# A change to a kernel

A Trainium2 kernel in raw Bass. Each change is traced through the code before it is run; then its result is given, and at the end why.

## The inputs

From the reference program:

~~~python
kernel_name = 'mk_adaln_d1_jaxref_r4_270ce2'
~~~

The reference program's inputs, by name, type and shape:

~~~text
L0_attn_x: float32 [16, 512, 256]
L0_attn_Wq: float32 [256, 256]
L0_attn_bq: float32 [256]
L0_attn_Wk: float32 [256, 256]
L0_attn_bk: float32 [256]
L0_attn_Wv: float32 [256, 256]
L0_attn_bv: float32 [256]
L0_attn_Wpos: float32 [256, 256]
L0_attn_bpos: float32 [256]
L0_attn_Wo: float32 [256, 256]
L0_attn_bo: float32 [256]
L0_ffn_router_w: float32 [16, 256]
L0_ffn_router_b: float32 [16]
L0_ffn_w1: float32 [1024, 256]
L0_ffn_b1: float32 [1024]
L0_ffn_w2: float32 [256, 1024]
L0_ffn_b2: float32 [256]
L0_c: float32 [16, 256]
L0_wmod: float32 [256, 1536]
~~~

## The kernel

This version passes the check below. Parts that the changes do not touch are left out, as marked.

~~~python
import numpy as np
import concourse.bass as bass
from concourse import mybir
f32 = mybir.dt.float32
f16 = mybir.dt.float16
bf16 = mybir.dt.bfloat16
ALU = mybir.AluOpType
ACT = mybir.ActivationFunctionType
AX = mybir.AxisListType
P = 128
B, T, D, H = 16, 512, 256, 16
DH = D // H
F = 1024
NBLK, TOPK = 16, 4
KD = D // P
NT = T // P
FT = F // P
R, S = 8, 64
G, BG = 4, 4
EW = T + S - 1
RW = 2 * T
WS = 16.0
W2S = 64.0
SOFT = 1.0 / (WS * WS * DH ** 0.5)
# ... lines 25 to 34 stand in the diff
    def __init__(self, eng, sem, base=0):
        self.eng, self.sem, self.base, self.n = eng, sem, base, 0
    def __call__(self, ins):
        self.n += 1
        ins.then_inc(self.sem, 1)
        self.eng.wait_ge(self.sem, self.base + self.n)
        return ins
def load_positions(sp, scr, dst, h, done):
    for r in range(R):
# ... lines 44 to 49 stand in the diff
    stats = sb("stats", [P, 2, NT, 6], f32)
    mv = sb("mv", [P, 2, NT, 2], f32)
    vare = sb("vare", [P, 2, NT], f32)
    rstd = sb("rstd", [P, 2, NT], f32)
# ... lines 54 to 57 left out
    w_full = sb("w_full", [P, KD, 3 * D], f32)
    w_hi = sb("w_hi", [P, KD, 3 * D], f16)
    w_lo = sb("w_lo", [P, KD, 3 * D], f16)
    wpos = sb("wpos", [P, KD, D], f32)
    wpos_hi = sb("wpos_hi", [P, KD, D], f16)
    wpos_lo = sb("wpos_lo", [P, KD, D], f16)
# ... lines 64 to 82 left out
    c_in, small_in = sem("c_in"), sem("small_in1")
# ... lines 84 to 95 left out
    whi_ready = sem("whi_ready")
    wlo_ready = sem("wlo_ready")
    poslo_ready = sem("poslo_ready")
# ... lines 99 to 111 left out
    v_ready = sem("v_ready")
# ... lines 113 to 119 left out
    passage = sem("passage")
# ... lines 121 to 123 left out
    x4 = io["x"].rearrange("b (t p) d -> b p t d", p=P)
    def load_x(eng, b, par):
        eng.dma_start(x_in[:, par], x4[bass.ds(b, 1)].rearrange("o p t d -> p (o t) d"))\
            .then_inc(x_loaded[par], 16)
    def store_rows(eng, b, par, hl, m):
        src, hs = (qk_hi, qk_lo)[hl], slice(m * H // KD, (m + 1) * H // KD)
        eng.dma_start(scr["qk"][hl, hs, bass.ds(b, 1)].rearrange("h o d i -> h (o d) i"), src[:, par, m])\
            .then_inc(out_done[par], 16)
    by_scalar = ((0, 2), (0, 3))
    with nc.Block() as block:
        @block.sync
        def _(sp):
            def store_qk(b, par):
                one = bass.ds(b, 1)
                for m in range(2 * KD):
                    sp.wait_ge(qklo_ready, 2 * KD * b + m + 1)
                    for hl, src in enumerate((qk_hi, qk_lo)):
                        if m < KD:
                            sp.dma_start(scr["q_split"][hl, :, m * P:(m + 1) * P, one, :]
# ... lines 143 to 146 left out
            kp = lambda ap: ap.rearrange("(k p) n -> p k n", p=P)
            sp.dma_start(ident[:, :], io["ident"]).then_inc(small_in, 16)
            load_x(sp, 0, 0)
            for n, w in enumerate(("wq", "wk", "wv")):
                sp.dma_start(w_full[:, :, n * D:(n + 1) * D], kp(io[w])).then_inc(w_in, 16)
            with nc.allow_non_contiguous_dma(reason="biases, 256 elements each"):
                for n, w in enumerate(("bq", "bk", "bpos")):
                    sp.dma_start(bias[:, n], io[w].rearrange("(k p) -> p k", p=P)).then_inc(small_in, 16)
            load_x(sp, 1, 1)
            for n, w in enumerate(("bo", "b2")):
                sp.dma_start(bob2[:, n], io[w].rearrange("(a n) -> a n", a=1).to_broadcast([B, D]))\
                    .then_inc(gates_in, 16)
            sp.dma_start(keep["bv"][:, :], io["bv2"]).then_inc(gates_in, 16)
# ... lines 160 to 162 left out
            for hl, part in enumerate((e_hi, e_lo)):
                for k in range(KD):
                    dst = scr["e"][hl, k * H // KD:(k + 1) * H // KD]
                    sp.dma_start(dst.rearrange("h d y -> (h d) y"), part[:, k]).then_inc(e_stored, 16)
            sp.wait_ge(e_stored, 16 * 2 * KD)
            for hp in (0, 1):
                load_positions(sp, scr, keep["e_shift"][hp], hp, keep["e_in"][hp])
            sp.wait_ge(rows_ready, 1)
            sp.dma_start(scr["rows"], rows[:, :, :]).then_inc(misc_done, 16)
# ... lines 172 to 178 left out
        def _(act):
            kp = lambda ap: ap.rearrange("(k p) n -> p k n", p=P)
            act.dma_start(cT[:, :, :], kp(io["cT"])).then_inc(c_in, 16)
            for n in range(3):
                cols = slice(2 * n * D, 2 * (n + 1) * D)
                act.dma_start(wmod[:, :, cols], kp(io["wmod"])[:, :, cols]).then_inc(wmod_in[n], 16)
                if n == 0:
                    act.dma_start(wpos[:, :, :], kp(io["wpos"])).then_inc(pos_in, 16)
            act.dma_start(enc[:, :, :, :], io["enc"]).then_inc(pos_in, 16)
            act.wait_ge(c_in, 16)
            nc.scalar.activation(c_e[:, :, :], cT[:, :, :], ACT.Exp, scale=-1.0).then_inc(e_neg, 1)
            def norm_out(b, par):
                act.wait_ge(t_ready, b + 1)
                for k in range(KD):
                    last_ = nc.scalar.activation(h_full[:, par, k], t_ps[:, k], ACT.Identity,
                                                 bias=mods[:, KD * SA + k, bass.ds(b, 1)],
                                                 scale=mods[:, KD * CA + k, bass.ds(b, 1)])
                last_.then_inc(h_ready, 1)
            def qkv_out(i, par):
# ... lines 198 to 203 left out
                for j in range(2):
                    act.wait_ge(v_ready, 2 * b + j + 1)
                    nc.scalar.copy(v_all[:, bass.ds(NT * b + 2 * j, 2), :], v_ps[:, j]).then_inc(v_stored, 1)
# ... lines 207 to 211 left out
            nc.scalar.mul(wpos_hi[:, :, :], wpos[:, :, :], WS).then_inc(whi_ready, 1)
            act.wait_ge(w_in, 48)
            nc.scalar.mul(w_hi[:, :, :], w_full[:, :, :], WS).then_inc(whi_ready, 1)
# ... lines 215 to 217 left out
            for par in (0, 1):
                act.sem_inc(out_done[par], 16 * OUTS)
# ... lines 220 to 240 left out
        def _(pool):
# ... lines 242 to 246 left out
            def low(b, par):
                pool.wait_ge(hi_ready, b + 1)
                nc.gpsimd.tensor_tensor(h_lo[:, par], h_full[:, par], h_hi[:, par], ALU.subtract)\
# ... lines 250 to 255 left out
        def _(dve):
            own = Chain(dve, dve_own)
            def norm(i, par):
# ... lines 259 to 263 left out
                alone(dve, passage)
# ... lines 265 to 269 left out
                for t in range(NT):
                    last_ = nc.vector.tensor_scalar(xn[:, par, t], x_in[:, par, t], mv[:, par, t, 0:1],
                                                    rstd[:, par, t:t + 1], ALU.subtract, ALU.mult)
# ... lines 273 to 276 left out
            def qk_low(b, par):
                for m in range(2 * KD):
                    dve.wait_ge(qkhi_ready, 2 * KD * b + m + 1)
                    nc.vector.scalar_tensor_tensor(out=qk_lo[:, par, m], in0=qk_ps[:, m],
                                                   scalar=bias[:, m // KD, m % KD:m % KD + 1],
                                                   in1=qk_hi[:, par, m], op0=ALU.add, op1=ALU.subtract)\
                        .then_inc(qklo_ready, 1)
            dve.wait_ge(e_neg, 1)
            own(nc.vector.tensor_scalar(c_r[:, :, :], c_e[:, :, :], 1.0, None, ALU.add))
            own(nc.vector.reciprocal(c_e[:, :, :], c_r[:, :, :]))
            nc.vector.tensor_tensor(silu[:, :, :], cT[:, :, :], c_e[:, :, :], ALU.mult).then_inc(silu_ready, 1)
            norm(0, 0)
            dve.wait_ge(small_in, 16 * NSMALL)
            nc.vector.tensor_scalar(bias[:, :, :], bias[:, :, :], WS, None, ALU.mult).then_inc(bias_ready, 1)
            dve.wait_ge(bias_ready, 1)
            first = qk_ps[:, 3, 0:2 * KD * B].rearrange("p (m b) -> p m b", b=B)
            dve.wait_ge(mods_ps, 1)
            own(nc.vector.tensor_copy(mods[:, KD * SA:KD * SA + KD], first[:, KD * SA:KD * SA + KD]))
# ... lines 295 to 306 stand in the diff
            own(nc.vector.tensor_copy(mods[:, KD * GA:], v_ps[:, 1].rearrange("p a n -> p (a n)")[:, 0:4 * KD * B]
                                      .rearrange("p (m b) -> p m b", b=B)))
            nc.vector.tensor_copy(g_row[:, :, :], v_ps[0:B, 0]).then_inc(gates_out, 1)
            for n in range(2 * KD):
                dve.wait_ge(ehi_ready, n + 1)
                nc.vector.scalar_tensor_tensor(out=e_lo[:, n // 2, (n % 2) * T:(n % 2) * T + T], in0=qk_ps[:, n],
                                               scalar=bias[:, 2, n // 2:n // 2 + 1],
                                               in1=e_hi[:, n // 2, (n % 2) * T:(n % 2) * T + T],
                                               op0=ALU.add, op1=ALU.subtract).then_inc(elo_ready, 1)
            own(nc.vector.tensor_scalar(mods[:, KD * CB:KD * CB + KD], mods[:, KD * CB:KD * CB + KD],
                                        1.0, None, ALU.add))
            dve.wait_ge(gates_in, 48)
            own(nc.vector.tensor_scalar(g_sign[:, :, :], g_row[:, :, :], 0.0, 2.0, ALU.is_ge, ALU.mult))
            own(nc.vector.tensor_scalar(g_sign[:, :, :], g_sign[:, :, :], -1.0, None, ALU.add))
            own(nc.vector.tensor_tensor(g_row[:, :, :], g_row[:, :, :], g_sign[:, :, :], ALU.mult))
            own(nc.vector.tensor_scalar(g_row[:, :, :], g_row[:, :, :], 0.25, None, ALU.max))
            own(nc.vector.tensor_tensor(g_row[:, :, :], g_row[:, :, :], g_sign[:, :, :], ALU.mult))
            own(nc.vector.tensor_scalar(rows[:, 1], g_row[:, 0], 1.0 / WS, None, ALU.mult))
            own(nc.vector.tensor_tensor(rows[:, 0], g_row[:, 0], bob2[:, 0], ALU.mult))
            own(nc.vector.tensor_scalar(rows[:, 2], g_row[:, 1], 1.0 / W2S, None, ALU.mult))
            nc.vector.tensor_tensor(rows[:, 3], g_row[:, 1], bob2[:, 1], ALU.mult).then_inc(rows_ready, 1)
# ... lines 328 to 337 left out
        def _(pe):
# ... lines 339 to 345 left out
            def qkv(b, par, first=False):
                pe.wait_ge(lo_ready, b + 1)
                parts = [(hi, w) for hi, w in ((h_hi, w_hi), (h_lo, w_hi), (h_hi, w_lo))]
# ... lines 349 to 360 left out
                for t in range(NT):
# ... lines 362 to 369 left out
                    if t % 2:
                        last_.then_inc(v_ready, 1)
# ... lines 372 to 380 left out
            pe.wait_ge(small_in, 16 * NSMALL)
# ... lines 382 to 391 left out
            pe.wait_ge(poslo_ready, 1)
            for n in range(2 * KD):
# ... lines 394 to 396 left out
                for k in range(KD):
                    for w, e in ((wpos_hi, 0), (wpos_lo, 0), (wpos_hi, 1)):
# ... lines 399 to 403 left out
            pe.wait_ge(wlo_ready, 1)
# ... lines 405 to 421 left out
def attend(nc, io, scr, keep, sb, pb, sem):
    v_all, ident = keep["v_all"], keep["ident"]
    NS = 4
    CH = 16
    NCH = S // CH
    q_rep = [sb(f"q_rep{i}", [P, G, T], f16) for i in (0, 1)]
    q_shift = [sb(f"q_shift{i}", [P, 2, B, S], f16) for i in (0, 1)]
    k_rep = [sb(f"k_rep{i}", [P, 2, G, T], f16) for i in (0, 1)]
# ... lines 430 to 432 left out
    stat_k = sb("stat_k", [P, NS, G, BG, R], f16)
    stat_e = sb("stat_e", [P, NS, 2, B, R], f16)
    neg_max = sb("neg_max", [P, NS], f32)
    shift = sb("shift", [P, NS], f32)
    probs = sb("probs", [P, NS, T], f32)
# ... lines 438 to 443 stand in the diff
    masks_in = sem("masks_in")
    head_in = [sem("head_in0"), sem("head_in1")]
    stat_ready = sem("stat_ready")
# ... lines 447 to 450 left out
    t_ready = [sem("t_ready0"), sem("t_ready1")]
    t_out = [sem("t_out0"), sem("t_out1")]
    v_ready = sem("v_ready2")
# ... lines 454 to 460 stand in the diff
    SET = 3
    with nc.Block() as block:
        @block.sync
        def _(sp):
            sp.dma_start(mask_b[:, :, :], io["mask_b"]).then_inc(masks_in, 16)
            sp.dma_start(mask_r[:, :], io["mask_r"]).then_inc(masks_in, 16)
            def load_head(h, hp):
                rows = bass.ds(h * DH, DH)
                def inc(dst, src):
                    sp.dma_start(dst, src).then_inc(head_in[hp], 16)
                one = bass.ds(h, 1)
                half = BG * DH
                for hl in (0, 1):
                    inc(q_shift[hp][:, hl],
                        scr["q_split"][hl, :, rows, :, :].rearrange("r d b s -> r d (b s)"))
                    inc(q_rep[hp][half * hl:half * hl + half],
                        scr["qk"][hl, one].rearrange("o (g b) d i -> (o b d) g i", g=G))
                    for twice in (0, 1):
                        inc(k_rep[hp][half * twice:half * twice + half, hl],
                            scr["qk"][hl, bass.ds(h + H, 1)].rearrange("o (g b) d i -> (o b d) g i", g=G))
            def store_out(h):
# ... lines 482 to 487 stand in the diff
                for hp in (0, 1):
# ... lines 489 to 505 stand in the diff
                pool.wait_ge(s_ready, n + 1)
                q = q_rep[hp].rearrange("p g (r s) -> p g r s", r=R)[:, :, :, bass.ds(step, 1)]
                q = q.rearrange("p g r s -> p g (r s)").unsqueeze(2).to_broadcast([P, G, BG, R])
                m = mask_b[:, :, :].unsqueeze(1).to_broadcast([P, G, BG, R])
                nc.gpsimd.tensor_tensor(stat_k[:, u], q, m, ALU.mult).then_inc(stat_ready, 1)
                q = q_shift[hp][:, :, :, bass.ds(step, 1)].rearrange("p l b s -> p (l b) s")
                m = mask_r[:, :].unsqueeze(1).to_broadcast([P, 2 * B, R])
                nc.gpsimd.tensor_tensor(stat_e[:, u].rearrange("p l b r -> p (l b) r"),
                                        q.to_broadcast([P, 2 * B, R]), m, ALU.mult).then_inc(stat_ready, 1)
            with pool.Fori(0, H // 2) as hh:
                for hp in (0, 1):
                    pool.wait_ge(head_in[hp], 16 * LOADS * (hh + 1))
                    alone(pool, passage_pool)
                    with pool.Fori(0, S // NS) as k:
                        for u in range(NS):
                            stage(hh, hp, NS * k + u, hh * (2 * S) + (S * hp + u) + k * NS, u)
        @block.scalar
        def _(act):
            act.sem_inc(exp_done, NS)
            act.sem_inc(t_out[0], HC)
            act.sem_inc(o_ready, 1)
            def exp(n, u):
                act.wait_ge(shift_ready, n + 1)
                nc.scalar.activation(probs[:, u], s_ps[:, u], ACT.Exp, bias=shift[:, u:u + 1], scale=SOFT)\
                    .then_inc(exp_done, 1)
            def out_even(m, cp, q):
                act.wait_ge(t_ready[0], m + 1)
                nc.scalar.copy(probs_t[cp][:, :, :, bass.ds(q, 1)].rearrange("p j c q -> p j (c q)"),
                               t_ps[:, 0].rearrange("p (j c) -> p j c", j=NT)).then_inc(t_out[0], 1)
            def out_pv(step, at):
                act.wait_ge(pv_done, step + 1)
                nc.scalar.copy(o_acc[:, :, :, bass.ds(at, CH)],
                               o_ps[:, :, :].rearrange("p g (r s) -> p g r s", r=R)).then_inc(o_ready, 1)
            with act.Fori(0, H // 2) as hh:
                for hp in (0, 1):
                    with act.Fori(0, NCH // 2) as cc:
                        for cp in (0, 1):
                            chunk = hh * (2 * NCH) + (NCH * hp + cp) + cc * 2
# ... lines 544 to 552 left out
                            if cp:
                                act.wait_ge(o_stored, 16 * G * (hh * 2 + hp + 1))
                                out_pv(chunk, cc * (2 * CH))
                            else:
                                out_pv(chunk, (NCH - 1) * CH - cc * (2 * CH))
            act.wait_ge(o_stored, 16 * G * H)
            out_pv(LAST, (NCH - 1) * CH)
        @block.vector
        def _(dve):
            dve.sem_inc(t_out[1], HC)
            nc.vector.memset(v_head[:, :, :], WS).then_inc(v_ready, 1)
            def row_max(n, u):
# ... lines 565 to 568 left out
                nc.vector.tensor_scalar(shift[:, u:u + 1], neg_max[:, u:u + 1], SOFT, None, ALU.mult)\
                    .then_inc(shift_ready, 1)
            def out_odd(m, cp, q):
                dve.wait_ge(t_ready[1], m + 1)
                nc.vector.tensor_copy(probs_t[cp][:, :, :, bass.ds(q, 1)].rearrange("p j c q -> p j (c q)"),
                                      t_ps[:, 1].rearrange("p (j c) -> p j c", j=NT)).then_inc(t_out[1], 1)
            with dve.Fori(0, H // 2) as hh:
                for hp in (0, 1):
                    with dve.Fori(0, NCH // 2) as cc:
                        for cp in (0, 1):
                            chunk = hh * (2 * NCH) + (NCH * hp + cp) + cc * 2
                            if cp:
                                dve.wait_ge(pv_done, chunk)
                                nc.vector.tensor_copy(v_head[:, :, 0:DH],
                                                      v_all[:, :, bass.ds((hh * 2 + hp) * DH, DH)])\
                                    .then_inc(v_ready, 1)
# ... lines 585 to 588 left out
                            with dve.Fori(1, CH // NS) as k:
                                n, m = chunk * CH + k * NS, chunk * HC + k * 2
                                row_max(n, 0)
                                out_odd(m - 1, cp, NS * k - 1)
                                for u in range(1, NS):
# ... lines 594 to 599 stand in the diff
                pe.wait_ge(exp_done, n + 1)
                pe.wait_ge(stat_ready, n * 2 + 2)
                for i, (ql, el) in enumerate(((0, 0), (1, 0), (0, 1))):
                    nc.tensor.matmul(s_ps[:, u], stat_e[:, u, ql], e_shift[hp][:, el, bass.ds(at, T)],
                                     start=(i == 0), stop=False, skip_group_check=True)
                for kl in (0, 1):
                    for g in range(G):
                        last_ = nc.tensor.matmul(s_ps[32 * g:32 * g + 32, u], stat_k[:, u, g], k_rep[hp][:, kl, g],
# ... lines 608 to 617 left out
            def values(step, buf, copies):
                for par in (0, 1):
                    pe.wait_ge(t_out[par], step * HC + HC)
                pe.wait_ge(v_ready, copies)
                pe.wait_ge(o_ready, step + 1)
                for g in range(G):
                    for j in range(NT):
                        for b in range(BG):
                            bb = g * BG + b
                            last_ = nc.tensor.matmul(o_ps[32 * b:32 * b + 32, g], v_head[:, bb * NT + j],
                                                     probs_t[buf][:, j, bb * R:(bb + 1) * R, :],
                                                     start=(j == 0), stop=(j == NT - 1), skip_group_check=True)
                last_.then_inc(pv_done, 1)
            with pe.Fori(0, H // 2) as hh:
                for hp in (0, 1):
                    pe.wait_ge(head_in[hp], 16 * LOADS * (hh + 1))
                    pe.wait_ge(e_in[hp], 16 * R * (hh + 1))
                    alone(pe, passage_pe)
                    with pe.Fori(0, NCH // 2) as cc:
                        for cp in (0, 1):
                            chunk = hh * (2 * NCH) + (NCH * hp + cp) + cc * 2
                            at = cc * (-2 * CH) + (S - 1 - CH * cp)
                            def steps(k):
                                n, m = chunk * CH + k * NS, chunk * HC + k * 2
                                scores(hp, n, at + k * -NS, 0)
                                if k > 0:
                                    turn(n - 1, m - 1, 3)
                                scores(hp, n + 1, at + k * -NS - 1, 1)
                                scores(hp, n + 2, at + k * -NS - 2, 2)
                                turn(n, m, 0)
                                scores(hp, n + 3, at + k * -NS - 3, 3)
# ... lines 649 to 652 left out
                            values(chunk, 1 - cp, hh * NCH + (hp * (NCH // 2) + SET + cp) + cc)
                            turn(chunk * CH + (CH - 1), chunk * HC + (HC - 1), 3)
            values(LAST, 1, LAST // 2 + SET)
def ffn(nc, io, scr, keep, sb, pb, sem, out):
    mods, ident, bv = keep["mods"], keep["ident"], keep["bv"]
    NR = 8
    wo_full = sb("wo_full", [P, KD, D], f32)
    w1_full = sb("w1_full", [P, KD, F], f32)
    w2_full = sb("w2_full", [P, FT, D], f32)
    wo_hi, wo_lo = sb("wo_hi", [P, KD, D], f16), sb("wo_lo", [P, KD, D], f16)
    w1_hi, w1_lo = sb("w1_hi", [P, KD, F], f16), sb("w1_lo", [P, KD, F], f16)
    w2_hi, w2_lo = sb("w2_hi", [P, FT, D], f16), sb("w2_lo", [P, FT, D], f16)
    wr_full = sb("wr_full", [P, KD, NBLK], f32)
    wr_hi, wr_lo = sb("wr_hi", [P, KD, NBLK], f16), sb("wr_lo", [P, KD, NBLK], f16)
    b1 = sb("b1", [P, FT], f32)
    rb = sb("rb", [P, NBLK], f32)
# ... lines 669 to 675 stand in the diff
    ga_bo = sb("ga_bo", [P, 2, D], f32)
    gates = sb("gates", [P, 2, 3, D], f32)
    o_hi, o_lo = sb("o_hi", [P, KD, T], f16), sb("o_lo", [P, KD, T], f16)
# ... lines 679 to 700 left out
    y = sb("y", [P, 2, NT, D], f32)
    a_ps = pb("a_ps", [P, 2 * T], f32)
    l_ps = pb("l_ps", [P, NT, NBLK], f32)
# ... lines 704 to 714 stand in the diff
    y_out = [sem("f_y_out0"), sem("f_y_out1")]
    rlo_ready = [sem("f_rlo_ready0"), sem("f_rlo_ready1")]
    NB_IN = 6
    NOWN = 17
    last = B - 1
    with nc.Block() as block:
        @block.sync
# ... lines 722 to 738 stand in the diff
            def load_ahead(b, par):
# ... lines 740 to 760 stand in the diff
                    store(bb * 2 + par, par)
                    load_gates(bb * 2 + par + 2, par)
            for par in (0, 1):
                store(B - 2 + par, par)
            for par in (0, 1):
                sp.wait_ge(y_out[par], 16 * (B // 2) + 16)
        @block.scalar
        def _(act):
# ... lines 769 to 783 stand in the diff
                    last_ = nc.scalar.activation(o_hi[:, k], pv[:, par, k], ACT.Identity, bias=bv[:, k:k + 1])
                last_.then_inc(s["ohi_ready"], 1)
            def norm_out(b):
                act.wait_ge(s["t_ready"], b + 1)
                for k in range(KD):
                    last_ = nc.scalar.activation(h_full[:, k], a_ps[:, k * T:(k + 1) * T], ACT.Identity,
                                                 bias=mods[:, KD * SB + k, bass.ds(b, 1)],
                                                 scale=mods[:, KD * CB + k, bass.ds(b, 1)])
                last_.then_inc(s["h_ready"], 1)
            def router_exp(b):
                act.wait_ge(s["le_in"], b + 1)
                nc.scalar.activation(lg[:, 1], lg[:, 0], ACT.Exp).then_inc(s["le_out"], 1)
# ... lines 796 to 798 left out
            def relus(b, ms):
                for m in ms:
                    act.wait_ge(s["r_ready"], b * FT + m + 1)
                    act.wait_ge(rlo_ready[m % 2], (b + 1) * (FT // 2))
                    nc.scalar.activation(r_full[:, m % NR], r_ps[:, m % 2], ACT.Relu, bias=b1[:, m:m + 1],
                                         scale=1.0 / WS).then_inc(s["relu_ready"], 1)
                    nc.scalar.activation(r_hi[:, m], r_ps[:, m % 2], ACT.Relu, bias=b1[:, m:m + 1],
                                         scale=1.0 / WS).then_inc(s["relu_ready"], 1)
# ... lines 807 to 818 stand in the diff
            with act.Fori(0, B // 2 - 1) as bb:
                for par in (0, 1):
                    body(bb * 2 + par, par)
# ... lines 822 to 824 left out
        def _(pool):
            nc.gpsimd.memset(half[:, :], -0.5).then_inc(s["half_set"], 1)
            pool.sem_inc(rlo_ready[0], FT // 2)
            pool.wait_ge(s["half_set"], 1)
            def add_bo(b, par, i):
                pool.wait_ge(b_in[par], 16 * NB_IN * (i + 1))
                nc.gpsimd.tensor_tensor(x_bo[:, :, :], x_in[:, par],
                                        ga_bo[:, par].unsqueeze(1).to_broadcast([P, NT, D]), ALU.add)\
# ... lines 833 to 836 left out
            def add_b2(b, par):
                nc.gpsimd.tensor_tensor(x2_b2[:, par], x2[:, :, :],
                                        gates[:, par, 2].unsqueeze(1).to_broadcast([P, NT, D]), ALU.add)\
                    .then_inc(s["xb2_ready"], 1)
            def relu_low(b, ms):
                for m in ms:
                    pool.wait_ge(s["relu_ready"], b * (2 * FT) + 2 * m + 2)
                    nc.gpsimd.tensor_tensor(r_lo[:, m], r_full[:, m % NR], r_hi[:, m], ALU.subtract)\
# ... lines 845 to 857 left out
                for par in (0, 1):
                    body(bb * 2 + par, par, bb)
            body(B - 2, 0, 0, ahead=False)
# ... lines 861 to 878 stand in the diff
                dve.wait_ge(s["ohi_ready"], b + 1)
                for k in range(KD):
                    last_ = nc.vector.scalar_tensor_tensor(out=o_lo[:, k], in0=pv[:, par, k], scalar=bv[:, k:k + 1],
                                                           in1=o_hi[:, k], op0=ALU.add, op1=ALU.subtract)
                last_.then_inc(s["olo_ready"], 1)
            def residual_norm(b, par, i):
                own = Chain(dve, s["own"], base=b * NOWN)
                dve.wait_ge(g_in[par], 16 * (i + 1))
                dve.wait_ge(s["wo_ready"], b + 1)
                own(nc.vector.tensor_tensor(x2[:, :, :], a_ps[:, :].rearrange("p (t d) -> p t d", t=NT),
                                            gates[:, par, 0].unsqueeze(1).to_broadcast([P, NT, D]), ALU.mult))
                dve.wait_ge(s["xbo_ready"], b + 1)
                own(nc.vector.tensor_tensor(x2[:, :, :], x2[:, :, :], x_bo[:, :, :], ALU.add))
# ... lines 892 to 894 left out
                alone(dve, s["passage"])
# ... lines 896 to 900 left out
                for t in range(NT):
                    last_ = nc.vector.tensor_scalar(xn[:, t], x2[:, t], mv[:, t, 0:1], rstd[:, t:t + 1],
                                                    ALU.subtract, ALU.mult)
                last_.then_inc(s["xn_ready"], 1)
                return own
            def high(b):
# ... lines 907 to 909 left out
                nc.vector.tensor_tensor(h_lo[:, :, :], h_full[:, :, :], h_hi[:, :, :], ALU.subtract)\
                    .then_inc(s["lo_ready"], 1)
            def choose(b, own):
                wide = lambda ap: ap.unsqueeze(2).to_broadcast([P, NT, NBLK])
                z, e, p = lg[:, 0], lg[:, 1], lg[:, 2]
                dve.wait_ge(s["lg_ready"], b + 1)
                own(nc.vector.scalar_tensor_tensor(out=p, in0=l_ps[:, :, :], scalar=1.0 / WS,
                                                   in1=rb[:, :].unsqueeze(1).to_broadcast([P, NT, NBLK]),
                                                   op0=ALU.mult, op1=ALU.add))
                own(nc.vector.tensor_reduce(red[:, 0], p, AX.X, ALU.max))
                nc.vector.tensor_tensor(z, p, wide(red[:, 0]), ALU.subtract).then_inc(s["le_in"], 1)
                dve.wait_ge(s["le_out"], b + 1)
                own(nc.vector.tensor_reduce(red[:, 1], e, AX.X, ALU.add))
                own(nc.vector.reciprocal(red[:, 2], red[:, 1]))
                own(nc.vector.tensor_tensor(p, e, wide(red[:, 2]), ALU.mult))
                alone(dve, s["passage"])
                for t in range(NT):
                    nc.vector.max(top8[:, t], p[:, t]).then_inc(s["max_ready"], 1)
                dve.wait_ge(s["max_ready"], NT * (b + 1))
                least = top8[:, :, TOPK - 1:TOPK].to_broadcast([P, NT, NBLK])
                own(nc.vector.tensor_tensor(above[:, :, :], p, least, ALU.is_gt))
                own(nc.vector.tensor_tensor(ties[:, :, NBLK:], p, least, ALU.is_equal))
                own(nc.vector.tensor_reduce(red[:, 3], above[:, :, :], AX.X, ALU.add))
                src, dst = ties, run_a
                for d in (1, 2, 4, 8):
                    own(nc.vector.tensor_tensor(dst[:, :, NBLK:], src[:, :, NBLK:], src[:, :, NBLK - d:2 * NBLK - d],
                                                ALU.add))
                    src, dst = dst, run_b if dst is run_a else run_a
                own(nc.vector.tensor_tensor(keep_m[:, :, :], src[:, :, NBLK:], wide(red[:, 3]), ALU.add))
                own(nc.vector.scalar_tensor_tensor(out=keep_m[:, :, :], in0=keep_m[:, :, :], scalar=TOPK + 0.5,
                                                   in1=ties[:, :, NBLK:], op0=ALU.is_le, op1=ALU.mult))
                own(nc.vector.tensor_tensor(keep_m[:, :, :], keep_m[:, :, :], above[:, :, :], ALU.add))
                assert own.n == NOWN, own.n
                nc.vector.tensor_scalar(off[:, :, :], keep_m[:, :, :], -1.0, OFF, ALU.add, ALU.mult)\
                    .then_inc(s["off_ready"], 1)
            def relu_low(b, ms):
                for m in ms:
                    dve.wait_ge(s["relu_ready"], b * (2 * FT) + 2 * m + 2)
                    nc.vector.tensor_tensor(r_lo[:, m], r_full[:, m % NR], r_hi[:, m], ALU.subtract)\
                        .then_inc(rlo_ready[1], 1)
            def finish(b, par, i):
                dve.wait_ge(y_out[par], 16 * (i + 1))
                dve.wait_ge(s["f_ready"], b + 1)
                nc.vector.tensor_tensor(y[:, par], f_ps[:, :, :],
                                        gates[:, par, 1].unsqueeze(1).to_broadcast([P, NT, D]), ALU.mult)\
                    .then_inc(s["scaled"], 1)
                dve.wait_ge(s["scaled"], b + 1)
                dve.wait_ge(s["xb2_ready"], b + 1)
                nc.vector.tensor_tensor(y[:, par], y[:, par], x2_b2[:, par], ALU.add).then_inc(s["y_ready"], 1)
            def body(b, par, i, i_next, ahead=True):
                dve.wait_ge(s["xb2_ready"], b + 1)
# ... lines 961 to 982 stand in the diff
            body(B - 2, 0, B // 2 - 1, B // 2 - 1, ahead=False)
            relu_low(last, (1, 3, 5, 7))
            finish(last, 1, B // 2 - 1)
        @block.tensor
        def _(pe):
            def parts(a_hi, a_lo, b_hi, b_lo):
                return (a_hi, b_hi), (a_lo, b_hi), (a_hi, b_lo)
            def project_out(b):
                pe.wait_ge(s["olo_ready"], b + 1)
                for t in range(NT):
                    n = 0
                    for k in range(KD):
                        for o, w in parts(o_hi, o_lo, wo_hi, wo_lo):
# ... lines 996 to 1006 left out
            def logits(b):
                pe.wait_ge(s["lo_ready"], b + 1)
                for t in range(NT):
                    n = 0
                    for k in range(KD):
                        for h, w in parts(h_hi, h_lo, wr_hi, wr_lo):
# ... lines 1013 to 1021 left out
            def hidden(b, ms, first=False):
                for m in ms:
                    if not (first and m < 2):
                        pe.wait_ge(s["relu_ready"], b * (2 * FT) + 2 * m - 2)
                    cols = slice(m * P, (m + 1) * P)
                    n = 0
                    for k in range(KD):
                        for w, h in ((w1_hi, h_hi), (w1_hi, h_lo), (w1_lo, h_hi)):
# ... lines 1030 to 1035 left out
            def down(b, ts):
                for t in ts:
                    n = 0
                    for k in range(FT):
                        if t == 0:
                            pe.wait_ge(rlo_ready[k % 2], b * (FT // 2) + (k // 2 + 1 + FT // 2))
                        for r, w in parts(r_hi, r_lo, w2_hi, w2_lo):
# ... lines 1043 to 1045 left out
                if NT - 1 in ts:
                    last_.then_inc(s["f_ready"], 1)
            def body(b, first=False):
# ... lines 1049 to 1051 left out
                turn(b + 1)
                if not first:
                    pe.wait_ge(s["y_ready"], b)
# ... lines 1055 to 1066 stand in the diff
                for par in (0, 1):
                    body(bb * 2 + par)
            body(B - 2)
            turn_mask(last)
            hidden(last, range(0, FT))
            pe.wait_ge(s["y_ready"], last)
            down(last, range(0, NT))
def program(nc, io, out):
    scr = {
        "qk": nc.dram_tensor("qk_scratch", [2, 2 * H, B, DH, T], f16, kind="Internal").ap(),
# ... lines 1077 to 1083 stand in the diff
    def tools(ctx):
        return (lambda n, sh, dt: ctx.enter_context(nc.sbuf_tensor(n, sh, dt)),
                lambda n, sh, dt: ctx.enter_context(nc.psum_tensor(n, sh, dt)),
                lambda n: ctx.enter_context(nc.semaphore(n)))
    with ExitStack() as whole:
        sb = tools(whole)[0]
# ... lines 1090 to 1096 left out
        with ExitStack() as values:
            keep["v_all"] = tools(values)[0]("v_all", [P, B * NT, D], f32)
            for part in (project, attend):
                with ExitStack() as ctx:
                    part(nc, io, scr, keep, *tools(ctx))
        with ExitStack() as ctx:
            ffn(nc, io, scr, keep, *tools(ctx), out)
def kernel(**inputs):
# ... lines 1105 to 1117 left out
    mask_b = np.zeros((2, BG, DH, BG, R), np.float16)
    for b in range(BG):
        mask_b[:, b, :, b, :] = 1
    mask_r = np.zeros((R, DH, R), np.float16)
# ... lines 1122 to 1126 left out
    arrays = {
        "x": a["x"], "cT": a["c"].T, "wmod": a["wmod"], "ident": np.eye(P, dtype=np.float32),
        "wq": a["Wq"], "wk": a["Wk"], "wv": a["Wv"], "wpos": a["Wpos"], "enc": encT,
        "bq": a["bq"], "bk": a["bk"], "bpos": a["bpos"], "bo": a["bo"], "b2": a["b2"],
        "bv2": a["bv"].reshape(KD, P).T, "wo": a["Wo"], "rwT": a["router_w"].T, "rb": a["router_b"],
        "w1T": a["w1"].T, "b1_2": a["b1"].reshape(FT, P).T, "w2T": a["w2"].T,
# ... lines 1133 to 1137 left out
    io = {k: nc.dram_tensor("in_" + k, v.shape, mybir.dt.from_np(v.dtype), kind="ExternalInput").ap()
          for k, v in arrays.items()}
    out = nc.dram_tensor("out_x", (B, T, D), f32, kind="ExternalOutput").ap()
    program(nc, io, out)
    r = run_bass_kernel_spmd(nc, [{"in_" + k: v for k, v in arrays.items()}], core_ids=[0])
    return r.results[0]["out_x"]
~~~

## The check

Each version is built for the chip and then run in the instruction-level simulator with its race detector on. The run must end, and the outputs must be finite and agree with the reference within bounds. A version can fail by a data race, a semaphore race, a deadlock, NaN or inf, wrong values, a read of memory that it has not written, or a refusal by the build. The simulator fills memory that was never written with NaN and refuses most reads of bytes that still belong to an earlier tile.

## Change 1, to the kernel above

~~~diff
--- before.py
+++ after.py
@@ -25,10 +25,8 @@
 EPS = 1e-5
 OFF = float(2 ** 60)
 SA, CA, GA, SB, CB, GB = range(6)
-def split_weight(dve, chain, hi, lo, full, scale):
-    chain(dve.tensor_scalar(full, full, scale, None, ALU.mult))
-    chain(dve.tensor_copy(hi, full))
-    return chain(dve.tensor_tensor(lo, full, hi, ALU.subtract))
+def low_part(dve, lo, hi, full, scale):
+    return dve.scalar_tensor_tensor(out=lo, in0=full, scalar=scale, in1=hi, op0=ALU.mult, op1=ALU.subtract)
 def alone(eng, passage):
     eng.sem_inc(passage, 1)
 class Chain:
@@ -44,6 +42,10 @@
         at = T - S - S * r
         sp.dma_start(dst[r * DH:(r + 1) * DH, :, 0:EW],
                      scr["e"][:, bass.ds(h, 1), :, at:at + EW].rearrange("l o d y -> (o d) l y")).then_inc(done, 16)
+def spread_sums(sp, scr, name, h, sums, store):
+    a = scr["o"][bass.ds(h, 1), DH] if name == "o" else scr["inv"][bass.ds(h, 1)]
+    a = a.rearrange("o b (c i) -> (o b c) i", i=B * T // P)
+    return sp.dma_start(a, sums[:, :]) if store else sp.dma_start(sums[:, :], a)
 def project(nc, io, scr, keep, sb, pb, sem):
     v_all, mods, ident = keep["v_all"], keep["mods"], keep["ident"]
     x_in = sb("x_in", [P, 2, NT, D], f32)
@@ -295,12 +297,9 @@
             nc.vector.tensor_scalar(mods[:, KD * CA:KD * CA + KD], first[:, KD * CA:KD * CA + KD],
                                     1.0, None, ALU.add).then_inc(mods_ready, 1)
             dve.wait_ge(whi_ready, 1)
-            nc.vector.scalar_tensor_tensor(out=wpos_lo[:, :, :], in0=wpos[:, :, :], scalar=WS,
-                                           in1=wpos_hi[:, :, :], op0=ALU.mult, op1=ALU.subtract)\
-                .then_inc(poslo_ready, 1)
+            low_part(nc.vector, wpos_lo[:, :, :], wpos_hi[:, :, :], wpos[:, :, :], WS).then_inc(poslo_ready, 1)
             dve.wait_ge(whi_ready, 2)
-            nc.vector.scalar_tensor_tensor(out=w_lo[:, :, :], in0=w_full[:, :, :], scalar=WS, in1=w_hi[:, :, :],
-                                           op0=ALU.mult, op1=ALU.subtract).then_inc(wlo_ready, 1)
+            low_part(nc.vector, w_lo[:, :, :], w_hi[:, :, :], w_full[:, :, :], WS).then_inc(wlo_ready, 1)
             high(0, 0)
             norm(0, 1)
             dve.wait_ge(mods_ps, 2)
@@ -438,6 +437,7 @@
     probs_t = [sb(f"probs_t{i}", [P, NT, B * R, CH], f32) for i in (0, 1)]
     v_head = sb("v_head", [P, B * NT, 2 * DH], f32)
     o_acc = sb("o_acc", [P, G, R, S], f32)
+    head_sums = sb("head_sums", [P, B * T // P], f32)
     s_ps = pb("s_ps", [P, NS, T], f32)
     t_ps = pb("t_ps2", [P, 2, T], f32)
     o_ps = pb("o_ps", [P, G, P], f32)
@@ -454,7 +454,8 @@
     pv_done = sem("pv_done")
     o_ready = sem("o_ready")
     o_stored = sem("o_stored")
-    passage_pe, passage_pool = sem("passage_pe"), sem("passage_pool")
+    sums_in, inv_ready, inv_stored = sem("sums_in"), sem("inv_ready"), sem("inv_stored")
+    passage_pe, passage_pool, passage_sp = sem("passage_pe"), sem("passage_pool"), sem("passage_sp")
     LOADS = 8
     HC = CH // 2
     LAST = H * NCH
@@ -482,6 +483,15 @@
                 for g in range(G):
                     dst = scr["o"][bass.ds(h, 1), :, g * BG:(g + 1) * BG, :].rearrange("o m b i -> b (o m) i")
                     sp.dma_start(dst, o_acc[:, g]).then_inc(o_stored, 16)
+            def load_sums(h):
+                sp.wait_ge(o_stored, 16 * G * (h + 1))
+                alone(sp, passage_sp)
+                spread_sums(sp, scr, "o", h, head_sums, False).then_inc(sums_in, 16)
+            def store_inv(h):
+                sp.wait_ge(inv_ready, h + 1)
+                alone(sp, passage_sp)
+                spread_sums(sp, scr, "inv", h, head_sums, True).then_inc(inv_stored, 16)
+            sp.sem_inc(inv_stored, 16)
             load_head(0, 0)
             load_head(1, 1)
             with sp.Fori(0, H // 2 - 1) as hh:
@@ -489,17 +499,27 @@
                     h = 2 * hh + hp
                     sp.wait_ge(o_ready, NCH * h + 2)
                     store_out(h)
+                    sp.wait_ge(inv_stored, 16 * h + 16)
+                    alone(sp, passage_sp)
+                    load_sums(h)
                     sp.wait_ge(s_ready, S * (h + 1) + NS)
                     load_head(h + 2, hp)
                     load_positions(sp, scr, e_shift[hp], h + 2, e_in[hp])
-            for h in (H - 2, H - 1, H):
+                    store_inv(h)
+            for h in (H - 2, H - 1):
                 sp.wait_ge(o_ready, NCH * h + 2)
                 store_out(h)
+                sp.wait_ge(inv_stored, 16 * h + 16)
+                load_sums(h)
+                store_inv(h)
+            sp.wait_ge(o_ready, NCH * H + 2)
+            store_out(H)
+            sp.wait_ge(inv_stored, 16 * H + 16)
             sp.wait_ge(o_stored, 16 * G * (H + 1))
         @block.gpsimd
         def _(pool):
-            nc.gpsimd.memset(probs_t[1][:, :, :, :], 0.0).then_inc(v_ready, 1)
-            nc.gpsimd.memset(o_acc[:, :, :, :], 0.0).then_inc(v_ready, 1)
+            nc.gpsimd.memset(probs_t[1][:, :, :, :], 1.0).then_inc(v_ready, 1)
+            nc.gpsimd.memset(o_acc[:, :, :, :], 1.0).then_inc(v_ready, 1)
             pool.sem_inc(s_ready, NS)
             pool.wait_ge(masks_in, 32)
             def stage(hh, hp, step, n, u):
@@ -594,6 +614,8 @@
                                     row_max(n + u, u)
                                 out_odd(m, cp, NS * k + 1)
                             out_odd(chunk * HC + (HC - 1), cp, CH - 1)
+                    dve.wait_ge(sums_in, 16 * (hh * 2 + hp + 1))
+                    nc.vector.reciprocal(head_sums[:, :], head_sums[:, :]).then_inc(inv_ready, 1)
         @block.tensor
         def _(pe):
             def scores(hp, n, at, u):
@@ -669,7 +691,7 @@
     ident_b = sb("ident_b", [P, P], bf16)
     spread = sb("spread", [NBLK, F], bf16)
     half = sb("half3", [P, NT], f32)
-    sums = sb("sums", [P, B * T * H // P], f32)
+    sums = sb("sums", [P, B * T // P], f32)
     x_in = sb("x_in3", [P, 2, NT, D], f32)
     pv = sb("pv", [P, 2, KD, T], f32)
     inv = sb("inv", [P, 2, KD, T], f32)
@@ -704,11 +726,11 @@
     m_ps = pb("m_ps", [NBLK, T], bf16)
     r_ps = pb("r_ps", [P, 2, T], f32)
     f_ps = pb("f_ps", [P, NT, D], f32)
-    names = ("sums_in", "sums_out", "inv_ready", "w_in0", "w_in1", "w_in2", "w_in3", "small_in", "w_split", "own",
+    names = ("sums_in", "sums_out", "inv_ready", "w_in0", "w_in1", "w_in2", "small_in", "w_split", "whi_ready", "own",
              "half_set", "pv_scaled", "ohi_ready", "olo_ready", "xbo_ready", "wo_ready", "x2_ready", "stats_ready", "aggr_ready", "max_ready",
              "vare_ready", "rstd_ready", "xb2_ready", "xn_ready", "t_ready", "h_ready", "hi_ready", "lo_ready",
              "lg_ready", "le_in", "le_out", "off_ready", "offt_ps", "offt_ready", "r_ready", "relu_ready",
-             "f_ready", "y_ready", "setup_own", "passage", "scaled")
+             "f_ready", "y_ready", "zeros_set", "passage", "scaled")
     s = {n: sem("f_" + n) for n in names}
     b_in = [sem("f_b_in0"), sem("f_b_in1")]
     g_in = [sem("f_g_in0"), sem("f_g_in1")]
@@ -722,17 +744,20 @@
         def _(sp):
             x4 = io["x"].rearrange("b (t p) d -> b p t d", p=P)
             out4 = out.rearrange("b (t p) d -> b p t d", p=P)
+            def halves(k):
+                return slice(1 + k * H // KD, 1 + (k + 1) * H // KD)
+            def load_inv(b, par):
+                for k in range(KD):
+                    sp.dma_start(inv[:, par, k], scr["inv"][halves(k), bass.ds(b, 1), :]
+                                 .to_broadcast([H // KD, DH, T])).then_inc(b_in[par], 16)
             def load(b, par):
                 def inc(dst, src):
                     sp.dma_start(dst, src).then_inc(b_in[par], 16)
                 one = bass.ds(b, 1)
+                for k in range(KD):
+                    inc(pv[:, par, k], scr["o"][halves(k), 0:DH, one, :].rearrange("h d o i -> h d (o i)"))
                 inc(x_in[:, par], x4[one].rearrange("o p t d -> p (o t) d"))
                 inc(ga_bo[:, par], scr["rows"][one, 0, :].to_broadcast([P, D]))
-                for k in range(KD):
-                    hs = slice(1 + k * H // KD, 1 + (k + 1) * H // KD)
-                    inc(pv[:, par, k], scr["o"][hs, 0:DH, one, :].rearrange("h d o i -> h d (o i)"))
-                    hs = slice(k * H // KD, (k + 1) * H // KD)
-                    inc(inv[:, par, k], scr["inv"][hs, one, :].to_broadcast([H // KD, DH, T]))
             def load_gates(b, par):
                 sp.dma_start(gates[:, par], scr["rows"][bass.ds(b, 1), 1:4, :].to_broadcast([P, 3, D]))\
                     .then_inc(g_in[par], 16)
@@ -740,21 +765,21 @@
                 sp.wait_ge(s["olo_ready"], b + 1)
                 sp.wait_ge(s["xbo_ready"], b + 1)
                 load(b + 2, par)
+                load_inv(b + 2, par)
             def store(b, par):
                 sp.wait_ge(s["y_ready"], b + 1)
                 sp.dma_start(out4[bass.ds(b, 1)].rearrange("o p t d -> p (o t) d"), y[:, par])\
                     .then_inc(y_out[par], 16)
-            sp.dma_start(sums[:, :],
-                         scr["o"][1:, DH, :, :].rearrange("h (b c) i -> h b (c i)", b=P // H))\
-                .then_inc(s["sums_in"], 16)
+            spread_sums(sp, scr, "o", H, sums, False).then_inc(s["sums_in"], 16)
+            load(0, 0)
             sp.wait_ge(s["inv_ready"], 1)
-            sp.dma_start(scr["inv"].rearrange("h (b c) i -> h b (c i)", b=P // H),
-                         sums[:, :]).then_inc(s["sums_out"], 16)
+            spread_sums(sp, scr, "inv", H, sums, True).then_inc(s["sums_out"], 16)
             sp.wait_ge(s["sums_out"], 16)
-            load(0, 0)
-            for par in (0, 1):
-                load_gates(par, par)
+            load_inv(0, 0)
+            load_gates(0, 0)
             load(1, 1)
+            load_inv(1, 1)
+            load_gates(1, 1)
             with sp.Fori(0, B // 2 - 1) as bb:
                 for par in (0, 1):
                     load_ahead(bb * 2 + par, par)
@@ -769,15 +794,17 @@
             kp = lambda ap: ap.rearrange("(k p) n -> p k n", p=P)
             act.dma_start(wo_full[:, :, :], kp(io["wo"])).then_inc(s["w_in0"], 16)
             act.dma_start(wr_full[:, :, :], kp(io["rwT"])).then_inc(s["w_in0"], 16)
-            act.dma_start(w1_full[:, :, :], kp(io["w1T"])).then_inc(s["w_in1"], 16)
-            act.dma_start(w2_full[:, :, :], kp(io["w2T"])).then_inc(s["w_in2"], 16)
             for dst, src in ((b1[:, :], io["b1_2"]), (rb[:, :], io["rb"].rearrange("(a n) -> a n", a=1)
                                                       .to_broadcast([P, NBLK])),
                              (ident_b[:, :], io["ident_b"]), (spread[:, :], io["spread"])):
                 act.dma_start(dst, src).then_inc(s["small_in"], 16)
+            act.dma_start(w1_full[:, :, :], kp(io["w1T"])).then_inc(s["w_in1"], 16)
+            act.dma_start(w2_full[:, :, :], kp(io["w2T"])).then_inc(s["w_in2"], 16)
             act.sem_inc(y_out[0], 16)
             act.sem_inc(y_out[1], 16)
             act.wait_ge(s["small_in"], 64)
+            def high_weight(hi, full, scale):
+                nc.scalar.mul(hi[:, :, :], full[:, :, :], scale).then_inc(s["whi_ready"], 1)
             def o_high(b, par):
                 act.wait_ge(s["pv_scaled"], b + 1)
                 for k in range(KD):
@@ -807,12 +834,19 @@
             def body(b, par, ahead=True):
                 relus(b, range(0, FT))
                 norm_out(b + 1)
-                router_exp(b + 1)
                 if ahead:
                     o_high(b + 2, par)
+                router_exp(b + 1)
                 router_mask(b + 1)
+            act.wait_ge(s["w_in0"], 32)
+            high_weight(wo_hi, wo_full, WS)
+            high_weight(wr_hi, wr_full, WS)
             o_high(0, 0)
+            act.wait_ge(s["w_in1"], 16)
+            high_weight(w1_hi, w1_full, WS)
             o_high(1, 1)
+            act.wait_ge(s["w_in2"], 16)
+            high_weight(w2_hi, w2_full, W2S)
             norm_out(0)
             router_exp(0)
             router_mask(0)
@@ -861,18 +895,14 @@
             relu_low(last, (0, 2, 4, 6))
         @block.vector
         def _(dve):
-            setup = Chain(dve, s["setup_own"])
             dve.wait_ge(s["sums_in"], 16)
             nc.vector.reciprocal(sums[:, :], sums[:, :]).then_inc(s["inv_ready"], 1)
-            def split(hi, lo, w, scale):
-                split_weight(nc.vector, setup, hi[:, :, :], lo[:, :, :], w[:, :, :], scale)
-            dve.wait_ge(s["w_in0"], 32)
-            split(wr_hi, wr_lo, wr_full, WS)
-            split(wo_hi, wo_lo, wo_full, WS)
-            dve.sem_inc(s["w_split"], 1)
             for buf in (ties, run_a, run_b):
-                setup(nc.vector.memset(buf[:, :, :], 0.0))
-            dve.wait_ge(s["small_in"], 64)
+                nc.vector.memset(buf[:, :, :], 0.0).then_inc(s["zeros_set"], 1)
+            dve.wait_ge(s["zeros_set"], 3)
+            def low_weight(n, lo, hi, full, scale):
+                dve.wait_ge(s["whi_ready"], n + 1)
+                low_part(nc.vector, lo[:, :, :], hi[:, :, :], full[:, :, :], scale).then_inc(s["w_split"], 1)
             def scale_pv(b, par, i):
                 dve.wait_ge(b_in[par], 16 * NB_IN * (i + 1))
                 nc.vector.tensor_tensor(pv[:, par], pv[:, par], inv[:, par], ALU.mult).then_inc(s["pv_scaled"], 1)
@@ -961,22 +991,21 @@
                 own = residual_norm(b + 1, 1 - par, i_next)
                 relu_low(b, (1, 3, 5, 7))
                 high(b + 1)
-                choose(b + 1, own)
                 if ahead:
                     scale_pv(b + 2, par, i + 1)
+                choose(b + 1, own)
                 finish(b, par, i)
             dve.sem_inc(rlo_ready[1], FT // 2)
+            low_weight(0, wo_lo, wo_hi, wo_full, WS)
+            low_weight(1, wr_lo, wr_hi, wr_full, WS)
+            dve.wait_ge(s["small_in"], 64)
             scale_pv(0, 0, 0)
+            low_weight(2, w1_lo, w1_hi, w1_full, WS)
             own0 = residual_norm(0, 0, 0)
             scale_pv(1, 1, 0)
             high(0)
+            low_weight(3, w2_lo, w2_hi, w2_full, W2S)
             choose(0, own0)
-            dve.wait_ge(s["w_in1"], 16)
-            split(w1_hi, w1_lo, w1_full, WS)
-            dve.sem_inc(s["w_split"], 1)
-            dve.wait_ge(s["w_in2"], 16)
-            split(w2_hi, w2_lo, w2_full, W2S)
-            dve.sem_inc(s["w_split"], 1)
             with dve.Fori(0, B // 2 - 1) as bb:
                 for par in (0, 1):
                     body(bb * 2 + par, par, bb, bb + par)
@@ -1055,12 +1084,12 @@
                 down(b, (0, 1))
                 logits(b + 1)
                 down(b, (2, 3))
-            pe.wait_ge(s["w_split"], 1)
+            pe.wait_ge(s["w_split"], 2)
             pe.wait_ge(s["small_in"], 64)
             project_out(0)
             turn(0)
             logits(0)
-            pe.wait_ge(s["w_split"], 3)
+            pe.wait_ge(s["w_split"], 4)
             body(0, first=True)
             body(1)
             with nc.Fori(1, B // 2 - 1, engines=[pe.engine], hint_back_edge=True) as bb:
@@ -1077,7 +1106,7 @@
         "q_split": nc.dram_tensor("qs_scratch", [2, R, D, B, S], f16, kind="Internal").ap(),
         "e": nc.dram_tensor("e_scratch", [2, H, DH, RW], f16, kind="Internal").ap(),
         "o": nc.dram_tensor("o_scratch", [H + 1, 2 * DH, B, T], f32, kind="Internal").ap(),
-        "inv": nc.dram_tensor("inv_scratch", [H, B, T], f32, kind="Internal").ap(),
+        "inv": nc.dram_tensor("inv_scratch", [H + 1, B, T], f32, kind="Internal").ap(),
         "rows": nc.dram_tensor("rows_scratch", [B, 4, D], f32, kind="Internal").ap(),
     }
     from contextlib import ExitStack
~~~

### Trace

1. The hunks in order.
 - `split_weight` becomes `low_part` (one `scalar_tensor_tensor`, fp32 and f16 in, f16 out).
 - New `spread_sums`: a DMA between one head slot of `scr["o"]` row `DH` or `scr["inv"]` and a [128, 64] tile.
 - project: two inline instructions become `low_part` calls.
 - attend: new `head_sums` and the semaphores `sums_in`, `inv_ready`, `inv_stored`, `passage_sp`.
 - attend sync: `load_sums`, `store_inv`, extra waits and a rewritten tail.
 - attend gpsimd: the memsets of `probs_t[1]` and `o_acc` go from 0.0 to 1.0.
 - attend vector: one reciprocal at the end of each head.
 - ffn: `sums` shrinks; names add `whi_ready` and `zeros_set`, and drop `w_in3` and `setup_own`.
 - ffn sync: `load` is split into `load` and `load_inv`; the prologue is reordered.
 - ffn scalar: four `high_weight` instructions; `o_high(b + 2)` moves ahead of `router_exp`.
 - ffn vector: four `low_weight` instructions; `scale_pv(b + 2)` moves ahead of `choose`.
 - ffn tensor: `w_split` thresholds become 2 and 4.
 - `inv_scratch` gets H + 1 slots.

2. `low_part(dve, lo, hi, full, scale)` computes full*scale - hi. Both project calls pass lo, hi, full, WS, which is the old instruction exactly. The ffn operands are whole SBUF tiles, all on partitions from 0, so both tensor inputs start in one quadrant. WS and W2S are powers of two, so the product is exact and the split is numerically the old one. This closes.

3. `spread_sums` shapes: `scr["o"][bass.ds(h, 1), DH]` is [1, 16, 512]. With i = 16*512/128 = 64, c = 8 and (o b c) = 128 rows. b steps 512 = 8*64, so b and c merge, and o has size 1. `scr["inv"][bass.ds(h, 1)]` has the same shape. `head_sums` and `sums` are [128, 64], matching element for element, and load and store use one mapping. The partition is dim 0 on the SBUF side. Closed.

4. What does slot h hold? `o_ready` starts at 1 and each `out_pv` adds 1, so `NCH * h + 2` (NCH = 4) is reached by the `out_pv` of chunk 0 of head h, which finishes head h-1. Slot h therefore holds head h-1, slot 0 is filler, and slots 1 to 16 are real. `halves(k)` gives 1..8 and 9..16, which agrees for both scratch tensors. The H + 1 slots cover h = 16.

5. Is slot 0's reciprocal finite? Its row `DH` comes from `o_acc`, set to 1.0, and from `out_pv(0, 48)` over columns 48 to 63. That uses `probs_t[1]` = 1.0 and `v_head` = WS, giving 512*16 = 8192. The sums are 1 or 8192, so no inf arises; with the old zeros it would have. `values` for chunk 0 waits for `v_ready` at 0 + SET = 3, the two pool memsets plus the vector memset. The 1.0 fill does not leak into slot 1: chunk 1 writes column 0, chunk 2 column 16, chunk 3 column 32, chunk 4 column 48. Closed.

6. `head_sums` hazards, h = 0: `sp.sem_inc(inv_stored, 16)` satisfies `16 * h + 16` = 16. `load_sums(0)` waits `o_stored` at 64, all four stores of 16 each, then loads and gives `sums_in` 16. The vector engine waits 16*(0+1) and inverts; `inv_ready` is 1. `store_inv(0)` waits 1 and brings `inv_stored` to 32. At h = 1 the load waits 32, so the earlier store has read the tile. At h = 7 the load waits 128, the initial 16 plus seven stores. At h = 15 it waits 256 = 16 + 15*16. The final wait is 272 = 16 + 16*16. Each counter has one DMA round in flight, at its full total, which is what the Trainium skill's DMA page requires before data may be taken as landed.

7. Can the new vector wait hang attend? The vector engine at the end of head h needs `load_sums(h)`, issued once chunk 0 of head h has reached `o_ready`. That chunk needs no later vector work than chunk 0 and chunk 1's start. The sync engine reaches iteration h after `store_inv(h-1)`, which needs the vector engine to have left head h-1, and it has. `load_head(h + 2)` still precedes `store_inv(h)`, and head h+1's data was requested in iteration h-1. The scalar wait `o_stored` at 64*(h+1) is fed by `store_out(h)`. No cycle.

8. Attend tail: h = 14 and 15 run store, load, `store_inv`; the vector engine makes exactly 16 reciprocals. Then `store_out(16)` waits `o_ready` 66. The scalar side does 64 chunk `out_pv`s plus `LAST`, plus the initial 1: 66. Its `o_stored` wait, 16*G*H, covers stores 0 to 15. The sync engine finally waits for all 17 stores, so ffn may read slot 16.

9. ffn prologue: `spread_sums(..., H, sums, False)`, vector reciprocal on `sums_in` 16, store on `inv_ready` 1, and `load_inv(0, 0)` only after `sums_out` 16. `load(0, 0)` moves earlier but touches `pv`, `x_in`, `ga_bo`, none of them dependent on `inv`. Count per batch: 2 + 1 + 1 + 2 = 6 = `NB_IN`. Both `scale_pv` and `add_bo` wait for the full 96 per round. `load_ahead(b)` waits for `olo_ready` b+1 and `xbo_ready` b+1, after every reader of `pv`, `inv`, `x_in` and `ga_bo` at batch b. Closed.

10. Weights: the scalar order is wo, wr, `o_high(0)`, w1, `o_high(1)`, w2, `norm_out(0)`, so `whi_ready` 1 to 4 mean wo, wr, w1, w2. The vector calls use n = 0 to 3 in that order. `w_in0` at 32 covers wo and wr. The tensor engine's `w_split` 2 covers wo and wr, and 4 covers all; the scalar's hi writes are ordered through `whi_ready`, then `w_split`. The `full` tiles are now only read.

11. Prologue cycle test: vector low 0 and 1, `scale_pv(0)` (scalar `o_high(0)`), low 2 (scalar w1), `residual_norm(0)` (tensor `project_out(0)`, needing `olo_ready` 1 and `w_split` 2), `scale_pv(1)`, `high(0)` (scalar w2, then `norm_out(0)`), low 3, `choose(0)` (tensor `logits(0)`). The tensor engine's wait for 4 comes after `logits(0)`. Every wait looks backward. The zero buffers have `zeros_set` 3, and `small_in` 64 precedes `rb`.

12. Steady reorder: could `o_hi`/`o_lo`, single buffers, be overwritten while `project_out(b+1)` reads them? `scale_pv(b + 2)` follows `residual_norm(b + 1)`, which waits `wo_ready` at b+2, after that projection. The scalar `o_high(b + 2)` waits `pv_scaled`, so it inherits the order. The scalar sequence `norm_out`, `o_high`, `router_exp` matches the vector sequence `high`, `scale_pv`, `choose`. The data for b+2 was requested by `load_ahead(b)`, which follows `store(b-1)` from the previous body. `own` is not touched by `scale_pv`, so NOWN = 17 holds.

13. Space: attend gains 256 B, ffn loses 3840 B per partition. Users of removed names in omitted lines cannot be seen; no printed line uses one.

14. The riskiest new access is the reuse of the single `head_sums` tile, closed by `sp.wait_ge(inv_stored, 16 * h + 16)`; the riskiest reorder is closed by the `wo_ready` wait. No fault was found, so the forecast is a pass.

Verdict before the run: it passes the check (chance of passing: 88 in 100).

### Result

The version passed the check.

## Why change 1 passed

A near version produced NaN or inf:

~~~text
NonfiniteError: head_sums has 2048 nonfinite elements, 25%
~~~

From that version to this one:

~~~diff
--- before.py
+++ after.py
@@ -519,5 +519,5 @@
         @block.gpsimd
         def _(pool):
-            nc.gpsimd.memset(probs_t[1][:, :, :, :], 0.0).then_inc(v_ready, 1)
+            nc.gpsimd.memset(probs_t[1][:, :, :, :], 1.0).then_inc(v_ready, 1)
             nc.gpsimd.memset(o_acc[:, :, :, :], 1.0).then_inc(v_ready, 1)
             pool.sem_inc(s_ready, NS)
~~~

The easiest place to break is the filler head in slot 0. The change makes the vector engine run `nc.vector.reciprocal(head_sums[:, :], head_sums[:, :])` for every head, and the first one it inverts is not a real head: `store_out(0)` runs after the `out_pv` of chunk 0. That call writes columns 48 to 63 of each 64-column row from products of `probs_t[1]`, which holds only what the pool memset put there. `o_acc` supplies the other 48 columns.

With `memset(probs_t[1][:, :, :, :], 1.0)` the row `DH` sums are 128 * 4 * 16 = 8192, and with `memset(o_acc[:, :, :, :], 1.0)` the rest are 1, so every reciprocal is finite.

The near version filled `probs_t[1]` with 0.0. Its sums in those columns are 0, so their reciprocals are infinite. The count fits: 16 batches * 8 rows * 16 columns = 2048 of 128 * 64 = 8192, the 25% of the message. The deciding point, that the nonfinite elements of `head_sums` fail the version here, comes from the message. In the printed code ffn reads slots 1 to 16 only (`halves` starts at 1), so those infinities would not reach the output.

The tile's reuse is kept in order by `sp.wait_ge(inv_stored, 16 * h + 16)`.

The trace in hindsight. The forecast was right. Step 5 decided it: it asked whether slot 0's reciprocal is finite and derived 1 and 8192, and the near run confirms the half about `probs_t[1]`. The case of `o_acc` left at 0.0 was not run by itself. The recounts hold: `o_ready` reaches 64 + 1 + 1 = 66, `inv_stored` ends at 16 + 16 * 16 = 272, `NB_IN` is 2 + 1 + 1 + 2 = 6, and `sums` falls from 4096 to 256 bytes, a loss of 3840. The pass settles, for the simulator, the doubt in step 13 about removed names in left-out lines, and agrees with steps 7 and 11 on deadlock. On the chip: not run.

To carry over. When a change adds a reciprocal over a buffer whose first round is filler, trace the filler back to each memset that feeds it, including one that arrives through a matmul, and check that none gives zero.
